# A change to a kernel

A Trainium2 kernel in raw Bass. Each change is traced through the code before it is run; then its result is given, and at the end why.

## The inputs

From the reference program:

~~~python
kernel_name = 'mk_gnn_preln_d4_gnn_r64_7e463f'
~~~

The reference program's inputs, by name, type and shape:

~~~text
x: float32 [100000, 64]
src: int32 [25000]
dst: int32 [25000]
edge_attr_16: float32 [25000, 16]
edge_attr_32: float32 [25000, 32]
edge_weight: float32 [25000]
L0_gnn_W_msg1: float32 [80, 16]
L0_gnn_b_msg1: float32 [16]
L0_gnn_W_skip1: float32 [64, 16]
L0_gnn_b_skip1: float32 [16]
L0_gnn_W_msg2: float32 [32, 16]
L0_gnn_b_msg2: float32 [16]
L0_gnn_W_skip2: float32 [16, 16]
L0_gnn_b_skip2: float32 [16]
L0_gnn_W_lin3: float32 [16, 64]
L0_gnn_b_lin3: float32 [64]
L1_gnn_W1: float32 [64, 160]
L1_gnn_b1: float32 [64]
L1_gnn_W2: float32 [64, 64]
L1_gnn_b2: float32 [64]
L1_gnn_w_ih: float32 [192, 64]
L1_gnn_w_hh: float32 [192, 64]
L1_gnn_b_ih: float32 [192]
L1_gnn_b_hh: float32 [192]
L2_gnn_W: float32 [11, 64, 64]
L2_gnn_bias: float32 [64]
L3_gnn_t: float32 [1]
~~~

## The kernel

This version passes the check below. Parts that the changes do not touch are left out, as marked.

~~~python
from contextlib import ExitStack, nullcontext
from math import comb, factorial
import concourse.bass as bass
from concourse import mybir
F32 = mybir.dt.float32
I32 = mybir.dt.int32
U32 = mybir.dt.uint32
ALU = mybir.AluOpType
ACT = mybir.ActivationFunctionType
AX = mybir.AxisListType
P = 128
N, D, E = 100000, 64, 25000
TILES = -(-E // P)
# ... lines 14 to 16 left out
BINS = 64
GROUP = 7
GROUPS = TILES // GROUP
# ... lines 20 to 22 left out
NP, NC = 125, 16
CHUNKS = N // (NP * NC)
assert CHUNKS % 2 == 0 and CHUNKS * NP * NC == N
class Stage:
# ... lines 27 to 30 left out
    def sb(self, name, shape, dt=F32):
        return self.ctx.enter_context(self.nc.sbuf_tensor(f"{self.name}_{name}", shape, dt))
# ... lines 33 to 37 left out
    def sem(self, name):
        self.sems.append(self.nc.alloc_semaphore(f"{self.name}_{name}"))
        return self.sems[-1]
# ... lines 41 to 46 left out
    def gate(self, eng, sem, value):
        eng.wait_ge(sem, value)
        if not isinstance(value, int):
            eng.sem_inc(self.passed, 1)
class Chain:
    def __init__(self, stage, eng, sem):
        self.stage, self.eng, self.sem, self.n, self.base = stage, eng, sem, 0, 0
    def link(self, ins):
        self.n += 1
        ins.then_inc(self.sem, 1)
        self.stage.gate(self.eng, self.sem, self.base + self.n)
def halves(eng, count, body):
    body(0, True, False)
    with eng.Fori(1, count - 1) as i:
        body(i, False, False)
    body(count - 1, False, True)
# ... lines 63 to 65 left out
    eng.affine_select(out=tile[:, :], in_=tile[:, :], compare_op=ALU.not_equal, fill=1.0, base=0,
                      pattern=[[-1, P]], channel_multiplier=1).then_inc(sem, 1)
SRC, DST, WGT, EA16, EA32, REC = 0, 1, 2, 3, 19, 52
NARROW = 4
def sort_edges(nc, name, width, key, ping, pong, inputs=None, table=None):
    st = Stage(nc, name)
# ... lines 72 to 78 left out
    base = st.sb("base", [P, BINS])
# ... lines 80 to 87 left out
    loaded, blank, consts, step, counted, summed = (st.sem(x) for x in ("loaded", "blank", "consts", "step", "counted", "summed"))
    staged = [st.sem(f"staged{h}") for h in (0, 1)]
    written = [st.sem(f"written{h}") for h in (0, 1)]
# ... lines 91 to 94 left out
    half = GROUPS // 2
    full, rest = E // TILES, E % TILES
# ... lines 97 to 154 left out
    def _(dve):
        ch = Chain(st, dve, step)
        link = ch.link
        dve.wait_ge(consts, 4)
        for n, (shift, bits) in enumerate(DIGITS):
# ... lines 160 to 175 left out
            ins = nc.vector.tensor_tensor(inbin[:, 1:], upto[:, 1:], upto[:, 0:BINS - 1], ALU.subtract)
# ... lines 177 to 187 left out
            def put(i, first, last):
                for h in (0, 1):
# ... lines 190 to 193 left out
                    nc.vector.tensor_copy(stage_r[h][:, :, :], rec[:, bass.ds(g, GROUP), :]).then_inc(staged[h], 1)
            halves(dve, half, put)
    st.close()
def broadcast(vector, partitions):
    return vector.rearrange("(a n) -> a n", a=1).to_broadcast([partitions, vector.shape[0]])
def by_chunk(table):
    return table[0:N, :].rearrange("(p c j) w -> p c j w", p=NP, c=CHUNKS)
class Norm:
    def __init__(self, st, nc):
# ... lines 203 to 233 stand in the diff
    parts = [(k, n, table, w) for k, (tables, w) in ins.items() for n, table in enumerate(tables)]
    tin = {k: [st.sb(f"in_{k}{h}", [NP, NC, w * len(ts)]) for h in (0, 1)] for k, (ts, w) in ins.items()}
    tout = {k: [st.sb(f"out_{k}{h}", [NP, NC, w]) for h in (0, 1)] for k, (_, w) in outs.items()}
    wt = st.sb("weights", [P, cols])
    bias = {k: st.sb(f"bias_{k}", [P, v.shape[0]]) for k, v in biases.items()}
    ident = st.sb("ident", [P, P])
    turned = [st.sb(f"turned{b}", [P, at_once, NP]) for b in (0, 1)]
    pturn = [st.ps(f"turn{b}", [P, 512]) for b in (0, 1)]
    banks = -(-at_once * cols // 512)
# ... lines 243 to 415 stand in the diff
def order_stage(nc, name, table, key, other, meta, zeroed_tables, degree=None):
    st = Stage(nc, name)
    keys, nxt, oth = (st.sb(n, [P, TILES], I32) for n in ("keys", "next", "other"))
    m = st.sb("meta", [P, META, TILES])
    mi = m[:, :, :].bitcast(U32)
    nextf, same, bumped = (st.sb(n, [P, TILES]) for n in ("next_f", "same", "bumped"))
    lastp = st.sb("last_partition", [P, 1])
    zero = st.sb("zero", [P, 4096])
    loaded, zeroed, set_, step, made, written = (
        st.sem(n) for n in ("loaded", "zeroed", "set", "step", "made", "written"))
    if degree is not None:
        key_a, nxt_a = st.sb("key_a", [P, TILES], I32), st.sb("next_a", [P, TILES], I32)
        after, deg, start, before = st.sb("after", [P, TILES]), st.sb("deg", [P, TILES]), st.sb("start", [P, 1]), st.sb("before", [1, P + 1])
# ... lines 429 to 434 left out
    for z in zeroed_tables:
        flat = z.rearrange("n w -> (n w)")
        size, at = flat.shape[0], 0
        while at < size:
            part = min(size - at, P * 4096) if size - at >= P else size - at
# ... lines 440 to 444 left out
    def _(pool):
        pool.memset(zero[:, :], 0.0).then_inc(zeroed, 1)
        pool.memset(lastp[:, :], 1.0).then_inc(zeroed, 1)
        pool.wait_ge(zeroed, 2)
        pool.affine_select(out=lastp[:, :], in_=lastp[:, :], compare_op=ALU.is_ge, fill=0.0, base=-(P - 1),
                           pattern=[[0, 1]], channel_multiplier=1).then_inc(zeroed, 1)
        if degree is not None:
            pool.iota(after[:, :], pattern=[[1, TILES]], base=1, channel_multiplier=TILES,
                      allow_small_or_imprecise_dtypes=True).then_inc(zeroed, 1)
# ... lines 454 to 490 left out
        ch = Chain(st, dve, step)
# ... lines 492 to 497 left out
        ch.link(nc.vector.scalar_tensor_tensor(out=bumped[:, :], in0=same[:, :], scalar=float(NO_ROW),
                                               in1=m[:, KEY, :], op0=ALU.mult, op1=ALU.add))
# ... lines 500 to 528 left out
    st = Stage(nc, "edge_features")
# ... lines 530 to 536 left out
    bias = st.sb("bias", [P, 32])
# ... lines 538 to 540 left out
    pout = st.ps("pout", [P, 512])
    zeroed, const, loaded_w, packed, turned, copied, multiplied, added = (
        st.sem(n) for n in ("zeroed", "const", "loaded_w", "packed", "turned", "copied", "multiplied", "added"))
    loaded = [st.sem(f"loaded{h}") for h in (0, 1)]
    stored = [st.sem(f"stored{h}") for h in (0, 1)]
    block = st.block()
    half = GROUPS // 2
# ... lines 548 to 559 left out
        def body(i, first, last):
            for h in (0, 1):
                if not first:
                    st.gate(sync, turned, 2 * i - 1 + h)
                sync.dma_start(attr[h][:, :, :], by_group(by_dst, 2 * i + h, EA16, EA16 + 48)).then_inc(loaded[h], 16)
# ... lines 565 to 622 left out
def edge_stage(nc, name, meta, gathers, gathered, width, setup, scatter=None, add=False):
    st = Stage(nc, name)
# ... lines 625 to 637 left out
    (const, loaded_m, idx_ready, to_ready, key_turned, same_made, values_ready, summed, copied, posted, cleared) = (
        st.sem(n) for n in ("const", "loaded_meta", "index_ready", "to_ready", "key_turned", "same_made",
                            "values_ready", "summed", "sum_copied", "posted", "cleared"))
    got = [st.sem(f"gathered{h}") for h in (0, 1)]
    put = [st.sem(f"scattered{h}") for h in (0, 1)]
    half = GROUPS // 2
    per = 16 * GROUP
    hook = setup(st, dict(m=m, rows=rows, values=values, sums=sums, got=got, values_ready=values_ready,
                          per=per * len(gathers), ident=ident, copied=copied, posted=posted, put=put, put_per=per, half=half))
# ... lines 647 to 686 left out
        def body(i, first, last):
            gather(i, 1, first)
            if scatter is not None:
                send(i, 0)
            if not last:
                gather(i + 1, 0, False)
            if scatter is not None:
                send(i, 1)
# ... lines 695 to 726 left out
        def body(i, first, last):
            for h in (0, 1):
                if h == 0:
                    turn_keys(i, 1, first)
                elif not last:
                    turn_keys(i + 1, 0, False)
                if "pe" in hook:
                    hook["pe"](pe, i, h, first)
                sum_up(i, h, first)
                if "pe_post" in hook:
                    hook["pe_post"](pe, i, h, first)
# ... lines 738 to 764 left out
    def _(dve):
# ... lines 766 to 780 left out
        def compare(i, h, first):
# ... lines 782 to 786 left out
            for row, mat in ((KEY, same), (PREV, carry)):
                ins = nc.vector.tensor_tensor(mat[h][:, :, :], turned,
# ... lines 789 to 791 left out
        def body(i, first, last):
            for h in (0, 1):
                if h == 0:
                    stage(i, 1, first)
                elif not last:
                    stage(i + 1, 0, False)
                compare(i, h, first)
                hook["values"](dve, i, h, first).then_inc(values_ready, 1)
                if scatter is not None:
                    stage_to(i, h, first)
            if "post" in hook:
                for h in (0, 1):
                    hook["post"](dve, i, h, first).then_inc(posted, 1)
# ... lines 805 to 807 left out
def conv_edges(nc, name, meta, p_table, eaw, agg):
    def setup(st, c):
        feat = [st.sb(f"feat{h}", [P, GROUP, 16]) for h in (0, 1)]
        arrived = [st.sem(f"feat_arrived{h}") for h in (0, 1)]
        def sync(eng, i, h, first):
            if not first:
                st.gate(eng, c["values_ready"], 2 * i - 1 + h)
            eng.dma_start(feat[h][:, :, :], by_group(eaw, 2 * i + h, 0, 16)).then_inc(arrived[h], 16)
        def values(dve, i, h, first):
            st.gate(dve, c["got"][h], (i + 1) * c["per"])
            st.gate(dve, arrived[h], (i + 1) * 16)
            return nc.vector.tensor_tensor(c["values"][h][:, :, :], c["rows"][h][:, :, :], feat[h][:, :, :], ALU.add)
        return {"sync": sync, "values": values}
    edge_stage(nc, name, meta, [(p_table, OTHER, 0, 16)], 16, 16, setup, scatter=agg)
def message_edges(nc, meta, h_table, ea32t, w1t, b1, w2t, b2, agg):
    def setup(st, c):
# ... lines 824 to 828 left out
        pt = st.ps("turn", [P, 1024])
        pm = st.ps("message", [P, 512])
        arrived = [st.sem(f"attr_arrived{h}") for h in (0, 1)]
        loaded_w, turned, moved, hidden, rectified, done = (
# ... lines 833 to 840 left out
        def sync(eng, i, h, first):
            if not first:
                st.gate(eng, hidden, 2 * i - 1 + h)
            eng.dma_start(attr[h][:, :], ea32t[:, bass.ds((2 * i + h) * (GROUP * P), GROUP * P)]).then_inc(arrived[h], 16)
        def pe(eng, i, h, first):
# ... lines 846 to 857 left out
            ins.then_inc(hidden, 1)
# ... lines 859 to 863 left out
            ins.then_inc(done, 1)
        def act(eng, i, h, first):
# ... lines 866 to 869 left out
            ins.then_inc(moved, 1)
# ... lines 871 to 873 left out
            for a, b in cuts:
                ins = nc.scalar.activation(zt[:, a:b], pt[0:D, a:b], ACT.Relu, bias=bias1[:, :])
            ins.then_inc(rectified, 1)
        def values(eng, i, h, first):
            st.gate(eng, done, 2 * i + h + 1)
            return nc.vector.tensor_tensor(c["values"][h][:, :, :], pm[:, 0:GROUP * D].rearrange("p (j w) -> p j w", w=D),
                                           bias2[:, None, :].to_broadcast([P, GROUP, D]), ALU.add)
        wait_w = lambda eng: eng.wait_ge(loaded_w, 16 * 5)
        return {"sync_start": sync_start, "sync": sync, "pe": pe, "pe_start": wait_w, "act_start": wait_w,
# ... lines 883 to 924 stand in the diff
def cheb_weights_stage(nc, w, taylor):
    st = Stage(nc, "cheb_weights")
    terms = w.shape[0]
    wk, v = st.sb("w", [D, terms, D]), st.sb("v", [D, terms, D])
    loaded, step, stored = st.sem("loaded"), st.sem("step"), st.sem("stored")
    block = st.block()
    @block.sync
    def _(sync):
        sync.dma_start(wk[:, :, :], w.rearrange("k i o -> i k o")).then_inc(loaded, 16)
        sync.wait_ge(step, terms * (terms + 1) // 2)
        sync.dma_start(taylor.rearrange("(k i) o -> i k o", i=D), v[:, :, :]).then_inc(stored, 16)
        sync.wait_ge(stored, 16)
    @block.vector
    def _(dve):
        ch = Chain(st, dve, step)
        dve.wait_ge(loaded, 16)
        for j in range(terms):
            for k in range(j, terms):
                c = (-1) ** (k - j) * comb(k, j) / factorial(k)
                if k == j:
                    ch.link(nc.vector.tensor_scalar(v[:, j, :], wk[:, k, :], c, None, ALU.mult))
                else:
                    ch.link(nc.vector.scalar_tensor_tensor(out=v[:, j, :], in0=wk[:, k, :], scalar=c, in1=v[:, j, :],
# ... lines 948 to 979 stand in the diff
SUBSTEPS, SERIES = 4, 20
EXPM_K = SUBSTEPS * SERIES
assert CHEB_K % 2 == 0 and EXPM_K % 2 == 0
LIST = 8
BODY = 2 * GROUP * P
BODIES = EP // BODY
ZERO_ROW = EP
def rounds(st, eng, bodies, body):
    with eng.Fori(0, BODIES) as i:
        with nullcontext() if isinstance(bodies, int) else eng.If(i < bodies):
            body(i)
def link_stage(nc, name, source, degree, info, bodies_in, meta, next_list, bodies_out):
    st = Stage(nc, name)
    first = degree is not None
    m = st.sb("meta", [P, META, TILES])
    mi = m[:, :, :].bitcast(U32)
    nxt, dst, same, low, last, pos, flag, tmp, rank = (
        st.sb(n, [P, TILES]) for n in ("next", "dst", "same", "low", "last", "pos", "flag", "tmp", "rank"))
    pointer, deg, std, npos = (st.sb(n, [P, TILES]) for n in ("pointer", "deg", "std", "npos"))
    at_node, at_dst, at_rank = (st.sb(n, [P, TILES], U32) for n in ("at_node", "at_dst", "at_rank"))
    pair, found = st.sb("pair", [P, TILES, 2]), st.sb("found", [P, TILES, 2])
# ... lines 1001 to 1008 left out
    starts, counted, total = st.sb("starts", [P, BODIES]), st.sb("counted", [P, BODIES]), st.sb("total", [P, 1])
    bodies_f, bodies_i, given = st.sb("bodies_f", [P, 1]), st.sb("bodies_i", [P, 1], I32), st.sb("given", [1, 1], I32)
    pranks, ptotals = st.ps("ranks", [P, TILES]), st.ps("totals", [P, TILES])
    loaded, const, step, staged, moved, moves, cleared, flagged, ranked, rooted, made, stored, asked, set_ = (
        st.sem(n) for n in ("loaded", "const", "step", "staged", "moved", "moves", "cleared", "flagged", "ranked",
# ... lines 1014 to 1016 left out
    def load(sync):
        if first:
            sync.dma_start(m[:, :, :], source).then_inc(loaded, 16)
            sync.dma_start(deg[:, :], degree.rearrange("(t p) -> p t", p=P)).then_inc(loaded, 16)
        else:
            rows = source[0:EP, :].rearrange("(t p) w -> p t w", p=P)
            for to, w in ((m[:, KEY, :], 0), (dst[:, :], 1), (m[:, WEIGHT, :], 2), (m[:, WEIGHT2, :], 3), (pointer[:, :], 4)):
                sync.dma_start(to, rows[:, :, w]).then_inc(loaded, 16)
            sync.dma_start(nxt[0:P - 1, :], rows[1:P, :, 0]).then_inc(loaded, 16)
            sync.dma_start(nxt[P - 1:P, 0:TILES - 1], rows[0:1, 1:TILES, 0]).then_inc(loaded, 16)
            sync.dma_start(given[:, :], bodies_in).then_inc(loaded, 16)
    def fill_and_store(sync):
        sync.dma_start(info.rearrange("(p n) w -> p n w", p=NP), blank_info[:, :, :]).then_inc(cleared, 16)
# ... lines 1030 to 1101 left out
        ch = Chain(st, dve, step)
        link, v = ch.link, nc.vector
# ... lines 1104 to 1155 left out
        ch.n, ch.base = after_head, bodies
# ... lines 1157 to 1194 left out
        pt, pr = st.ps("turn", [P, 1024]), st.ps("product", [P, 512])
        loaded_w, moved, tcopied, done = (st.sem(n) for n in ("loaded_w", "sums_turned", "turned_copied", "product_done"))
        stored = [st.sem(f"stored{h}") for h in (0, 1)]
# ... lines 1198 to 1214 left out
        def act_post(eng, i, h, first):
            g = 2 * i + h
            st.gate(eng, moved, g + 1)
            if not (first and h == 0):
                st.gate(eng, done, g)
            nc.scalar.activation(turned[:, :], pt[0:D, 0:GROUP * P], ACT.Copy).then_inc(tcopied, 1)
# ... lines 1221 to 1224 left out
        def post(eng, i, h, first):
            st.gate(eng, done, 2 * i + h + 1)
            if not first:
                st.gate(eng, c["put"][h], i * c["put_per"])
            return nc.vector.tensor_copy(sent[h][:, :, :], pr[:, 0:GROUP * D].rearrange("p (j w) -> p j w", w=D))
# ... lines 1230 to 1239 left out
    ch = Chain(st, dve, sem)
# ... lines 1241 to 1248 left out
        stored = [st.sem(f"stored{h}") for h in (0, 1)]
# ... lines 1250 to 1262 left out
        def post(eng, i, h, first):
            st.gate(eng, c["copied"], (2 * i + h + 1) * GROUP)
            if not first:
                st.gate(eng, c["put"][h], i * c["put_per"])
                st.gate(eng, stored[h], i * 16)
            return nc.vector.tensor_scalar(sent[h][:, :, :], c["sums"][h][:, :, :], coef[:, 1:2], None, ALU.mult)
# ... lines 1269 to 1274 left out
def tier_stage(nc, name, meta, bodies_in, before, tables, level, pairs, target, taylor=None, expm=None):
    st = Stage(nc, name)
# ... lines 1277 to 1280 left out
    two = lambda n, shape, dt=F32: [st.sb(f"{n}{h}", shape, dt) for h in (0, 1)]
# ... lines 1282 to 1289 left out
     turned_s, tcopied, product, checked, tested, level_ready, sent, put, placed, cstep) = (st.sem(n) for n in (
         "const", "loaded", "staged", "gathered", "key_turned", "same_made", "values_ready", "summed", "sum_copied",
         "stored", "step", "cleared", "scaled", "sums_turned", "turned_copied", "product", "checked", "tested",
         "level_ready", "sent", "put", "placed", "coef_step"))
    placed_free = st.sem("added")
# ... lines 1295 to 1297 left out
        pt = st.ps("turn", [P, 1024])
        kept = sums
# ... lines 1300 to 1304 left out
        kept = two("term", [P, GROUP, D])
        n_loads = 5
    pr = st.ps("product", [P, 512])
    weight = WEIGHT2 if taylor is not None else WEIGHT
    block = st.block()
    per = 2 * GROUP * 16
# ... lines 1311 to 1341 left out
            def body(i):
                c = n * bodies + i
                for h in (0, 1):
                    if taylor is not None:
                        st.gate(sync, copied, c * (2 * GROUP) + (h + 1) * GROUP)
                    else:
                        st.gate(sync, scaled, c * 2 + (h + 1))
                    sync.dma_start(by_group(into, 2 * i + h, 0, D), kept[h][:, :, :]).then_inc(stored, 16)
# ... lines 1350 to 1361 left out
            def body(i):
                c = n * bodies + i
                st.gate(pool, staged, c + 1)
                for h in (0, 1):
                    for j in range(GROUP):
                        pool.indirect_dma_start(rows[h][:, j, :], None, source,
                                                bass.IndirectOffsetOnAxis(ap=index[h][:, j:j + 1], axis=0)).then_inc(got, 16)
# ... lines 1369 to 1523 left out
    x1, h1, agg3 = dram("x1", [N, D]), dram("h1", [N, D]), dram("agg3", [N, D])
# ... lines 1525 to 1547 left out
    x2, h2, h3 = dram("x2", [N, D]), dram("h2", [N, D]), dram("h3", [N, D])
# ... lines 1549 to 1579 left out
    for _ in range(SUBSTEPS):
# ... lines 1581 to 1591 left out
~~~

## The check

Each version is built for the chip and then run in the instruction-level simulator with its race detector on. The run must end, and the outputs must be finite and agree with the reference within bounds. A version can fail by a data race, a semaphore race, a deadlock, NaN or inf, wrong values, a read of memory that it has not written, or a refusal by the build. The simulator fills memory that was never written with NaN and refuses most reads of bytes that still belong to an earlier tile.

## Change 1, to the kernel above

~~~diff
--- before.py
+++ after.py
@@ -203,31 +203,51 @@
         self.st, self.nc = st, nc
         self.total = [st.sb(f"ln_total{h}", [NP, NC]) for h in (0, 1)]
         self.var = [st.sb(f"ln_var{h}", [NP, NC]) for h in (0, 1)]
-        self.std = [st.sb(f"ln_std{h}", [NP, NC]) for h in (0, 1)]
         self.centred = [st.sb(f"ln_centred{h}", [NP, NC, D]) for h in (0, 1)]
         self.square = [st.sb(f"ln_square{h}", [NP, NC, D]) for h in (0, 1)]
         self.eps = st.sb("ln_eps", [NP, 1])
         self.is_centred, self.is_squared, self.is_var, self.is_std = (
             st.sem(f"ln_{x}") for x in ("centred", "squared", "var", "std"))
-    def vector(self, ch, h, chunk, x, out):
-        nc, st, dve = self.nc, self.st, ch.eng
-        row = lambda t: t[:, :, None].to_broadcast([NP, NC, D])
+    def centre(self, ch, h, x):
+        nc = self.nc
         ch.link(nc.vector.tensor_reduce(self.total[h][:, :], x, AX.X, ALU.add))
         ch.link(nc.vector.tensor_scalar(self.total[h][:, :], self.total[h][:, :], -1.0 / D, None, ALU.mult))
-        nc.vector.tensor_tensor(self.centred[h][:, :, :], x, row(self.total[h]), ALU.add).then_inc(self.is_centred, 1)
-        st.gate(dve, self.is_squared, chunk + 1)
-        nc.vector.tensor_reduce(self.var[h][:, :], self.square[h][:, :, :], AX.X, ALU.add).then_inc(self.is_var, 1)
-        st.gate(dve, self.is_std, chunk + 1)
-        ch.link(nc.vector.reciprocal(self.std[h][:, :], self.std[h][:, :]))
+        return nc.vector.tensor_tensor(self.centred[h][:, :, :], x, per_node(self.total[h]), ALU.add).then_inc(self.is_centred, 1)
+    def square_up(self, act, i, h):
+        self.st.gate(act, self.is_centred, 2 * i + h + 1)
+        self.nc.scalar.activation(self.square[h][:, :, :], self.centred[h][:, :, :], ACT.Square).then_inc(self.is_squared, 1)
+    def variance(self, ch, i, h):
+        self.st.gate(ch.eng, self.is_squared, 2 * i + h + 1)
+        self.nc.vector.tensor_reduce(self.var[h][:, :], self.square[h][:, :, :], AX.X, ALU.add).then_inc(self.is_var, 1)
+    def root(self, act, i, h):
+        self.st.gate(act, self.is_var, 2 * i + h + 1)
+        self.nc.scalar.activation(self.var[h][:, :], self.var[h][:, :], ACT.Sqrt, bias=self.eps[:, :],
+                                  scale=1.0 / D).then_inc(self.is_std, 1)
+    def finish(self, ch, i, h, out):
+        nc = self.nc
+        self.st.gate(ch.eng, self.is_std, 2 * i + h + 1)
+        ch.link(nc.vector.reciprocal(self.var[h][:, :], self.var[h][:, :]))
         return nc.vector.scalar_tensor_tensor(out=out, in0=self.centred[h][:, :, :], scalar=0.0,
-                                              in1=row(self.std[h]), op0=ALU.max, op1=ALU.mult)
-    def scalar(self, act, h, chunk):
-        nc, st = self.nc, self.st
-        st.gate(act, self.is_centred, chunk + 1)
-        nc.scalar.activation(self.square[h][:, :, :], self.centred[h][:, :, :], ACT.Square).then_inc(self.is_squared, 1)
-        st.gate(act, self.is_var, chunk + 1)
-        nc.scalar.activation(self.std[h][:, :], self.var[h][:, :], ACT.Sqrt, bias=self.eps[:, :],
-                             scale=1.0 / D).then_inc(self.is_std, 1)
+                                              in1=per_node(self.var[h]), op0=ALU.max, op1=ALU.mult)
+def per_node(t):
+    return t[:, :, None].to_broadcast([NP, NC, D])
+def slots(eng, phases, pair=None):
+    half = CHUNKS // 2
+    def two(i):
+        if pair is not None:
+            pair(i)
+        for h in (0, 1):
+            for lag, f in phases:
+                chunk = 2 * i + h - lag if isinstance(i, int) else 0
+                back = (h - lag) // 2
+                if 0 <= chunk < CHUNKS:
+                    f(i - -back if back else i, (h - lag) % 2)
+    two(0)
+    two(1)
+    with eng.Fori(2, half) as i:
+        two(i)
+    for i in range(half, half + -(-max(lag for lag, _ in phases) // 2)):
+        two(i)
 def node_stage(nc, name, ins, outs, units, at_once, cols, weights, biases, setup):
     st = Stage(nc, name)
     steps = units // at_once
@@ -243,173 +263,192 @@
     pout = [st.ps(f"product{b}", [P, banks * 512]) for b in (0, 1)]
     zeroed, const, loaded_w, step = (st.sem(x) for x in ("zeroed", "const", "loaded_w", "dve_step"))
     loaded = [st.sem(f"loaded{h}") for h in (0, 1)]
-    stored = [st.sem(f"stored{h}") for h in (0, 1)]
-    ready, moved, copied, done, used, finished = (
-        st.sem(x) for x in ("source_ready", "transposed", "copied", "multiplied", "product_used", "chunk_done"))
-    hook = setup(st, tin, tout, bias)
+    stored = {k: [st.sem(f"stored_{k}{h}") for h in (0, 1)] for k in outs}
+    ready, moved, copied, done, used = (
+        st.sem(x) for x in ("source_ready", "transposed", "copied", "multiplied", "product_used"))
+    def arrived(eng, i, h):
+        st.gate(eng, loaded[h], (i + 1) * (16 * len(parts)))
+    def writable(eng, k, i, h):
+        if not (isinstance(i, int) and i == 0):
+            st.gate(eng, stored[k][h], i * 16)
+    def product(s, eng, i, h):
+        st.gate(eng, done, (2 * i + h) * steps + (s + 1))
+        return pout[(h * steps + s) % 2][0:NP, 0:at_once * cols]
+    hook = setup(st, tin=tin, tout=tout, bias=bias, arrived=arrived, writable=writable, product=product, used=used, ready=ready)
     block = st.block()
     half = CHUNKS // 2
     src = hook["source"]
-    def chunk_done(n):
-        return (finished, n) if "vector_post" in hook else (used, n * steps)
     @block.gpsimd
     def _(pool):
         pool.memset(wt[:, :], 0.0).then_inc(zeroed, 1)
-        if "eps" in hook:
-            pool.memset(hook["eps"][:, :], 1e-5).then_inc(zeroed, 1)
+        if hook["norm"]:
+            pool.memset(hook["norm"].eps[:, :], 1e-5).then_inc(zeroed, 1)
         identity(st, pool, ident, const)
+    blanks = 2 if hook["norm"] else 1
     @block.sync
     def _(sync):
-        pool_sets = 2 if "eps" in hook else 1
-        sync.wait_ge(zeroed, pool_sets)
+        sync.wait_ge(zeroed, blanks)
         for r, c, a in weights:
             sync.dma_start(wt[r:r + a.shape[0], c:c + a.shape[1]], a).then_inc(loaded_w, 16)
         for k, v in biases.items():
             sync.dma_start(bias[k][:, :], broadcast(v, P)).then_inc(loaded_w, 16)
-        def load(i, h, first):
-            if not first:
-                st.gate(sync, *chunk_done(2 * i - 1 + h))
+        def load(i, h):
+            chunk = 2 * i + h
+            if not (isinstance(i, int) and i == 0):
+                st.gate(sync, hook["inputs_read"], chunk - 1)
+                if hook["turns_inputs"]:
+                    st.gate(sync, moved, chunk * steps - steps)
             for k, n, table, w in parts:
-                sync.dma_start(tin[k][h][:, :, n * w:(n + 1) * w], by_chunk(table)[:, bass.ds(2 * i + h, 1), :, :]
+                sync.dma_start(tin[k][h][:, :, n * w:(n + 1) * w], by_chunk(table)[:, bass.ds(chunk, 1), :, :]
                                .rearrange("p c j w -> p (c j) w")).then_inc(loaded[h], 16)
-        def body(i, first, last):
-            for h in (0, 1):
-                load(i, h, first)
-        halves(sync, half, body)
+        slots(sync, [(0, load)])
     @block.scalar
     def _(act):
-        act.wait_ge(zeroed, 2 if "eps" in hook else 1)
-        def copies(i, h, first, last):
-            for s in range(steps):
+        act.wait_ge(zeroed, blanks)
+        def copy(s):
+            def f(i, h):
                 n = (2 * i + h) * steps + s
                 b = (h * steps + s) % 2
                 st.gate(act, moved, n + 1)
-                if not (first and h * steps + s < 2):
+                if not (isinstance(n, int) and n < 2):
                     st.gate(act, done, n - 1)
                 nc.scalar.activation(turned[b][:, :, :], pturn[b][:, 0:at_once * NP].rearrange("p (u n) -> p u n", n=NP),
                                      ACT.Copy).then_inc(copied, 1)
-        def store(i, h):
-            st.gate(act, *chunk_done(2 * i + h + 1))
-            for k, (table, w) in outs.items():
-                act.dma_start(by_chunk(table)[:, bass.ds(2 * i + h, 1), :, :].rearrange("p c j w -> p (c j) w"),
-                              tout[k][h][:, :, :]).then_inc(stored[h], 16)
-        def body(i, first, last):
+            return f
+        def store(k):
+            def f(i, h):
+                st.gate(act, hook["written"][k][0], 2 * i + h + 1)
+                act.dma_start(by_chunk(outs[k][0])[:, bass.ds(2 * i + h, 1), :, :].rearrange("p c j w -> p (c j) w"),
+                              tout[k][h][:, :, :]).then_inc(stored[k][h], 16)
+            return f
+        slots(act, hook["scalar"](act, [copy(s) for s in range(steps)])
+              + [(lag, store(k)) for k, (_, lag) in hook["written"].items()])
+        for k in outs:
             for h in (0, 1):
-                if "act_pre" in hook:
-                    hook["act_pre"](act, i, h)
-                copies(i, h, first, last)
-                if "act_post" in hook:
-                    hook["act_post"](act, i, h)
-                store(i, h)
-        halves(act, half, body)
-        for h in (0, 1):
-            act.wait_ge(stored[h], 16 * len(outs) * half)
+                act.wait_ge(stored[k][h], 16 * half)
     @block.tensor
     def _(pe):
         pe.wait_ge(const, 2)
         pe.wait_ge(loaded_w, 16 * (len(weights) + len(biases)))
-        def turn(i, h, s, first):
+        def turn(i, h, s):
             n = (2 * i + h) * steps + s
             b = (h * steps + s) % 2
             if s == 0:
-                if ready is not None and "vector_pre" in hook:
+                if hook["turns_inputs"]:
+                    arrived(pe, i, h)
+                else:
                     st.gate(pe, ready, 2 * i + h + 1)
-                else:
-                    st.gate(pe, loaded[h], (i + 1) * 16 * len(parts))
-            if not (first and h * steps + s < 2):
+            if not (isinstance(n, int) and n < 2):
                 st.gate(pe, copied, n - 1)
             for u in range(at_once):
                 ins_ = nc.tensor.transpose(pturn[b][:, u * NP:(u + 1) * NP], src(h, s * at_once + u), ident[0:NP, 0:NP])
             ins_.then_inc(moved, 1)
-        def multiply(i, h, s, first):
+        def multiply(i, h, s):
             n = (2 * i + h) * steps + s
             b = (h * steps + s) % 2
             st.gate(pe, copied, n + 1)
-            if not (first and h * steps + s < 2):
+            if not (isinstance(n, int) and n < 2):
                 st.gate(pe, used, n - 1)
             for u in range(at_once):
                 ins_ = nc.tensor.matmul(pout[b][0:NP, u * cols:(u + 1) * cols], turned[b][:, u, :], wt[:, :],
                                         start=True, stop=True)
             ins_.then_inc(done, 1)
-        def body(i, first, last):
-            for h in (0, 1):
-                turn(i, h, 0, first)
-                for s in range(steps):
-                    if s + 1 < steps:
-                        turn(i, h, s + 1, first)
-                    multiply(i, h, s, first)
-        halves(pe, half, body)
+        def work(i, h):
+            turn(i, h, 0)
+            for s in range(steps):
+                if s + 1 < steps:
+                    turn(i, h, s + 1)
+                multiply(i, h, s)
+        slots(pe, [(0, work)])
     @block.vector
     def _(dve):
         ch = Chain(st, dve, step)
-        dve.wait_ge(zeroed, 2 if "eps" in hook else 1)
         dve.wait_ge(loaded_w, 16 * (len(weights) + len(biases)))
         if "vector_start" in hook:
             hook["vector_start"](dve)
-        def body(i, first, last):
-            ch.n, ch.base = 0, i * body.links
-            for h in (0, 1):
-                st.gate(dve, loaded[h], (i + 1) * 16 * len(parts))
-                if not first:
-                    st.gate(dve, stored[h], i * 16 * len(outs))
-                if "vector_pre" in hook:
-                    hook["vector_pre"](ch, i, h).then_inc(ready, 1)
-                for s in range(steps):
-                    n = (2 * i + h) * steps + s
-                    b = (h * steps + s) % 2
-                    st.gate(dve, done, n + 1)
-                    hook["vector_step"](ch, i, h, s, pout[b][0:NP, 0:at_once * cols]).then_inc(used, 1)
-                if "vector_post" in hook:
-                    st.gate(dve, used, (2 * i + h + 1) * steps)
-                    hook["vector_post"](ch, i, h).then_inc(finished, 1)
-            body.links = ch.n
-        body.links = 0
-        halves(dve, half, body)
+        marks = []
+        def pair(i):
+            if isinstance(i, int) and i <= 2:
+                marks.append(ch.n)
+            elif not isinstance(i, int):
+                per = ch.n - marks[1]
+                ch.n, ch.base = 0, i * per + (marks[1] - per)
+                marks[2:] = [per]
+            else:
+                if i == half:
+                    ch.n, ch.base = marks[1] + marks[2] * (half - 1), 0
+        slots(dve, hook["vector"](ch), pair)
     st.close()
 def projection_stage(nc, name, ins, p_table, q_table, w_msg, w_skip, b_skip, per_unit, normed):
     width = P // per_unit
-    def setup(st, tin, tout, bias):
+    def setup(st, tin, tout, bias, arrived, writable, product, used, ready):
         hid = [st.sb(f"hidden{h}", [NP, NC, width]) for h in (0, 1)]
         flat = [t[:, :, :].rearrange("p j w -> p (j w)") for t in hid]
-        at_once = 4 if normed else 2
-        hook = {"source": lambda h, u: flat[h][:, u * P:(u + 1) * P]}
-        if normed:
-            ln = Norm(st, nc)
-            hook["eps"] = ln.eps
-            hook["act_pre"] = lambda act, i, h: ln.scalar(act, h, 2 * i + h)
-            hook["vector_pre"] = lambda ch, i, h: ln.vector(ch, h, 2 * i + h, tin["x"][h][:, :, :], hid[h][:, :, :])
-        else:
-            def pre(ch, i, h):
+        steps, at_once = (2, 4) if normed else (1, 2)
+        put = st.sem("outputs_made")
+        ln = Norm(st, nc) if normed else None
+        def vector(ch):
+            def centre(i, h):
+                arrived(ch.eng, i, h)
+                ln.centre(ch, h, tin["x"][h][:, :, :])
+            def finish(i, h):
+                ln.finish(ch, i, h, hid[h][:, :, :]).then_inc(ready, 1)
+            def hidden(i, h):
+                arrived(ch.eng, i, h)
                 ch.link(nc.vector.tensor_tensor(hid[h][:, :, :], tin["agg"][h][:, :, :], tin["q"][h][:, :, :], ALU.add))
-                return nc.vector.tensor_scalar(hid[h][:, :, :], hid[h][:, :, :], 0.0, None, ALU.max)
-            hook["vector_pre"] = pre
-        def step(ch, i, h, s, prod):
-            m = at_once * per_unit
-            o = prod.rearrange("p (j w) -> p j w", w=32)
-            nc.vector.tensor_copy(tout["p"][h][:, s * m:(s + 1) * m, :], o[:, :, 0:16])
-            return nc.vector.tensor_tensor(tout["q"][h][:, s * m:(s + 1) * m, :], o[:, :, 16:32],
-                                           bias["skip"][0:NP, None, :].to_broadcast([NP, m, 16]), ALU.add)
-        hook["vector_step"] = step
-        return hook
+                nc.vector.tensor_scalar(hid[h][:, :, :], hid[h][:, :, :], 0.0, None, ALU.max).then_inc(ready, 1)
+            def take(i, h):
+                m = at_once * per_unit
+                for k in ("p", "q"):
+                    writable(ch.eng, k, i, h)
+                for s in range(steps):
+                    o = product(s, ch.eng, i, h).rearrange("p (j w) -> p j w", w=32)
+                    nc.vector.tensor_copy(tout["p"][h][:, s * m:(s + 1) * m, :], o[:, :, 0:16])
+                    nc.vector.tensor_tensor(tout["q"][h][:, s * m:(s + 1) * m, :], o[:, :, 16:32],
+                                            bias["skip"][0:NP, None, :].to_broadcast([NP, m, 16]), ALU.add).then_inc(used, 1)
+                st.gate(ch.eng, used, (2 * i + h + 1) * steps)
+                ch.eng.sem_inc(put, 1)
+            return [(0, centre), (1, finish), (0, lambda i, h: ln.variance(ch, i, h)), (2, take)] if normed else [(0, hidden), (1, take)]
+        def scalar(act, copies):
+            if normed:
+                return ([(0, lambda i, h: ln.square_up(act, i, h))] + [(1, f) for f in copies]
+                        + [(0, lambda i, h: ln.root(act, i, h))])
+            return [(0, f) for f in copies]
+        last = 2 if normed else 1
+        return {"source": lambda h, u: flat[h][:, u * P:(u + 1) * P], "norm": ln, "turns_inputs": False, "vector": vector,
+                "scalar": scalar, "inputs_read": ln.is_centred if normed else ready, "written": {"p": (put, last), "q": (put, last)}}
     weights = [(k * width, k * 32 + c, a) for k in range(per_unit) for c, a in ((0, w_msg), (16, w_skip))]
     node_stage(nc, name, ins, {"p": (p_table, 16), "q": (q_table, 16)}, NC // per_unit, 4 if normed else 2,
                32 * per_unit, weights, {"skip": b_skip}, setup)
 def lin3_stage(nc, x, agg, q, w_lin3, b_lin3, x1, h1):
-    def setup(st, tin, tout, bias):
+    def setup(st, tin, tout, bias, arrived, writable, product, used, ready):
         ln = Norm(st, nc)
         hid = [st.sb(f"hidden{h}", [NP, NC, 16]) for h in (0, 1)]
+        part = [st.sb(f"part{h}", [NP, NC, D]) for h in (0, 1)]
         flat = [t[:, :, :].rearrange("p j w -> p (j w)") for t in hid]
-        def pre(ch, i, h):
-            ch.link(nc.vector.tensor_tensor(tout["x1"][h][:, :, :], tin["x"][h][:, :, :],
-                                            bias["lin3"][0:NP, None, :].to_broadcast([NP, NC, D]), ALU.add))
-            return nc.vector.tensor_tensor(hid[h][:, :, :], tin["agg"][h][:, :, :], tin["q"][h][:, :, :], ALU.add)
-        def step(ch, i, h, s, prod):
-            part = tout["x1"][h][:, :, :].rearrange("p j w -> p (j w)")
-            return nc.vector.tensor_tensor(part, part, prod, ALU.add)
-        return {"source": lambda h, u: flat[h][:, u * P:(u + 1) * P], "eps": ln.eps, "vector_pre": pre,
-                "vector_step": step,
-                "act_post": lambda act, i, h: ln.scalar(act, h, 2 * i + h),
-                "vector_post": lambda ch, i, h: ln.vector(ch, h, 2 * i + h, tout["x1"][h][:, :, :], tout["h1"][h][:, :, :])}
+        added, ended = st.sem("x_and_bias"), st.sem("h1_made")
+        def vector(ch):
+            def prepare(i, h):
+                arrived(ch.eng, i, h)
+                nc.vector.tensor_tensor(hid[h][:, :, :], tin["agg"][h][:, :, :], tin["q"][h][:, :, :], ALU.add).then_inc(ready, 1)
+                nc.vector.tensor_tensor(part[h][:, :, :], tin["x"][h][:, :, :],
+                                        bias["lin3"][0:NP, None, :].to_broadcast([NP, NC, D]), ALU.add).then_inc(added, 1)
+            def add_up(i, h):
+                writable(ch.eng, "x1", i, h)
+                prod = product(0, ch.eng, i, h)
+                st.gate(ch.eng, added, 2 * i + h + 1)
+                nc.vector.tensor_tensor(tout["x1"][h][:, :, :].rearrange("p j w -> p (j w)"),
+                                        part[h][:, :, :].rearrange("p j w -> p (j w)"), prod, ALU.add).then_inc(used, 1)
+                st.gate(ch.eng, used, 2 * i + h + 1)
+                ln.centre(ch, h, tout["x1"][h][:, :, :])
+            def finish(i, h):
+                writable(ch.eng, "h1", i, h)
+                ln.finish(ch, i, h, tout["h1"][h][:, :, :]).then_inc(ended, 1)
+            return [(0, prepare), (1, add_up), (2, finish), (1, lambda i, h: ln.variance(ch, i, h))]
+        return {"source": lambda h, u: flat[h][:, u * P:(u + 1) * P], "norm": ln, "turns_inputs": False, "vector": vector,
+                "scalar": lambda act, copies: ([(0, f) for f in copies] + [(1, lambda i, h: ln.square_up(act, i, h)),
+                                                                             (1, lambda i, h: ln.root(act, i, h))]),
+                "inputs_read": added, "written": {"x1": (used, 1), "h1": (ended, 2)}}
     node_stage(nc, "lin3", {"x": ([x], D), "agg": ([agg], 16), "q": ([q], 16)}, {"x1": (x1, D), "h1": (h1, D)}, 2, 2, 512,
                [(16 * k, D * k, w_lin3) for k in range(8)], {"lin3": b_lin3}, setup)
 KEY, PREV, LAST, OWN, OTHER, WEIGHT, WEIGHT2, META = range(8)
@@ -883,42 +922,64 @@
                 "act": act, "vector_start": wait_w, "values": values}
     edge_stage(nc, "messages", meta, [(h_table, OTHER, 0, D), (h_table, OWN, D, D)], P, D, setup, scatter=agg)
 def gru_stage(nc, x1, h1, agg, w_iht, w_hht, b_ih, b_hh, x2, h2):
-    def setup(st, tin, tout, bias):
+    def setup(st, tin, tout, bias, arrived, writable, product, used, ready):
         ln = Norm(st, nc)
         gates = [st.sb(f"gates{h}", [NP, NC, 4 * D]) for h in (0, 1)]
         new = [st.sb(f"new{h}", [NP, NC, D]) for h in (0, 1)]
-        mix = [st.sb(f"mix{h}", [NP, NC, D]) for h in (0, 1)]
+        rest = [st.sb(f"rest{h}", [NP, NC, D]) for h in (0, 1)]
+        kept = [st.sb(f"kept{h}", [NP, NC, D]) for h in (0, 1)]
         both = st.sb("bias_both", [NP, 4 * D])
-        opened, pre, tanhed, bstep, stepped = (st.sem(n) for n in ("gates_open", "new_before", "new_done", "bias_step", "steps_seen"))
+        flipped, opened, pre, tanhed, bstep, read, mixed, ended = (st.sem(n) for n in (
+            "z_flipped", "gates_open", "new_before", "new_done", "bias_step", "inputs_read", "x2_made", "h2_made"))
         def vector_start(dve):
             ch = Chain(st, dve, bstep)
             ch.link(nc.vector.tensor_tensor(both[:, 0:2 * D], bias["ih"][0:NP, 0:2 * D], bias["hh"][0:NP, 0:2 * D], ALU.add))
             ch.link(nc.vector.tensor_copy(both[:, 2 * D:3 * D], bias["ih"][0:NP, 2 * D:3 * D]))
             ch.link(nc.vector.tensor_copy(both[:, 3 * D:4 * D], bias["hh"][0:NP, 2 * D:3 * D]))
-        def step(ch, i, h, s, prod):
-            return nc.vector.tensor_tensor(gates[h][:, 4 * s:4 * s + 4, :], prod.rearrange("p (u w) -> p u w", u=4),
-                                           both[:, None, :].to_broadcast([NP, 4, 4 * D]), ALU.add)
-        def act_post(act, i, h):
-            chunk = 2 * i + h
-            st.gate(act, stepped, chunk + 1)
-            nc.scalar.activation(gates[h][:, :, 0:2 * D], gates[h][:, :, 0:2 * D], ACT.Sigmoid).then_inc(opened, 1)
-            st.gate(act, pre, chunk + 1)
-            nc.scalar.activation(new[h][:, :, :], new[h][:, :, :], ACT.Tanh).then_inc(tanhed, 1)
-            ln.scalar(act, h, chunk)
-        def post(ch, i, h):
-            dve, chunk, g = ch.eng, 2 * i + h, gates[h]
-            dve.sem_inc(stepped, 1)
-            st.gate(dve, opened, chunk + 1)
-            ch.link(nc.vector.tensor_tensor(new[h][:, :, :], g[:, :, 0:D], g[:, :, 3 * D:4 * D], ALU.mult))
-            nc.vector.tensor_tensor(new[h][:, :, :], new[h][:, :, :], g[:, :, 2 * D:3 * D], ALU.add).then_inc(pre, 1)
-            st.gate(dve, tanhed, chunk + 1)
-            ch.link(nc.vector.tensor_tensor(mix[h][:, :, :], tin["state"][h][:, :, 0:D], new[h][:, :, :], ALU.subtract))
-            ch.link(nc.vector.tensor_tensor(mix[h][:, :, :], mix[h][:, :, :], g[:, :, D:2 * D], ALU.mult))
-            ch.link(nc.vector.tensor_tensor(mix[h][:, :, :], mix[h][:, :, :], new[h][:, :, :], ALU.add))
-            ch.link(nc.vector.tensor_tensor(tout["x2"][h][:, :, :], mix[h][:, :, :], tin["x1"][h][:, :, :], ALU.add))
-            return ln.vector(ch, h, chunk, tout["x2"][h][:, :, :], tout["h2"][h][:, :, :])
-        return {"source": lambda h, u: tin["state"][h][:, u, :], "eps": ln.eps, "vector_start": vector_start,
-                "vector_step": step, "act_post": act_post, "vector_post": post}
+        def vector(ch):
+            def gather_gates(steps):
+                def f(i, h):
+                    for s in steps:
+                        nc.vector.tensor_tensor(gates[h][:, 4 * s:4 * s + 4, :],
+                                                product(s, ch.eng, i, h).rearrange("p (u w) -> p u w", u=4),
+                                                both[:, None, :].to_broadcast([NP, 4, 4 * D]), ALU.add).then_inc(used, 1)
+                return f
+            def open_gates(i, h):
+                g, chunk = gates[h], 2 * i + h
+                arrived(ch.eng, i, h)
+                st.gate(ch.eng, opened, chunk + 1)
+                ch.link(nc.vector.tensor_tensor(new[h][:, :, :], g[:, :, 0:D], g[:, :, 3 * D:4 * D], ALU.mult))
+                nc.vector.tensor_tensor(new[h][:, :, :], new[h][:, :, :], g[:, :, 2 * D:3 * D], ALU.add).then_inc(pre, 1)
+                ch.link(nc.vector.tensor_tensor(kept[h][:, :, :], tin["state"][h][:, :, 0:D], g[:, :, D:2 * D], ALU.mult))
+                nc.vector.tensor_tensor(kept[h][:, :, :], kept[h][:, :, :], tin["x1"][h][:, :, :], ALU.add).then_inc(read, 1)
+            def mix(i, h):
+                chunk = 2 * i + h
+                writable(ch.eng, "x2", i, h)
+                st.gate(ch.eng, tanhed, chunk + 1)
+                st.gate(ch.eng, read, chunk + 1)
+                ch.link(nc.vector.tensor_tensor(new[h][:, :, :], new[h][:, :, :], rest[h][:, :, :], ALU.mult))
+                nc.vector.tensor_tensor(tout["x2"][h][:, :, :], new[h][:, :, :], kept[h][:, :, :], ALU.add).then_inc(mixed, 1)
+                st.gate(ch.eng, mixed, chunk + 1)
+                ln.centre(ch, h, tout["x2"][h][:, :, :])
+            def finish(i, h):
+                writable(ch.eng, "h2", i, h)
+                ln.finish(ch, i, h, tout["h2"][h][:, :, :]).then_inc(ended, 1)
+            return [(1, gather_gates((0, 1))), (2, mix), (1, gather_gates((2, 3))), (2, lambda i, h: ln.variance(ch, i, h)),
+                    (1, open_gates), (2, finish)]
+        def scalar(act, copies):
+            def open_gates(i, h):
+                chunk = 2 * i + h
+                st.gate(act, used, (chunk + 1) * len(copies))
+                nc.scalar.activation(rest[h][:, :, :], gates[h][:, :, D:2 * D], ACT.Sigmoid, scale=-1.0).then_inc(flipped, 1)
+                st.gate(act, flipped, chunk + 1)
+                nc.scalar.activation(gates[h][:, :, 0:2 * D], gates[h][:, :, 0:2 * D], ACT.Sigmoid).then_inc(opened, 1)
+            def tanh(i, h):
+                st.gate(act, pre, 2 * i + h + 1)
+                nc.scalar.activation(new[h][:, :, :], new[h][:, :, :], ACT.Tanh).then_inc(tanhed, 1)
+            return [(1, copies[2]), (1, copies[3]), (2, lambda i, h: ln.square_up(act, i, h)), (1, open_gates),
+                    (2, lambda i, h: ln.root(act, i, h)), (0, copies[0]), (0, copies[1]), (1, tanh)]
+        return {"source": lambda h, u: tin["state"][h][:, u, :], "norm": ln, "turns_inputs": True, "vector_start": vector_start,
+                "vector": vector, "scalar": scalar, "inputs_read": read, "written": {"x2": (mixed, 2), "h2": (ended, 2)}}
     node_stage(nc, "gru", {"state": ([h1, agg], D), "x1": ([x1], D)}, {"x2": (x2, D), "h2": (h2, D)}, NC, 4, 4 * D,
                [(0, 0, w_hht[:, 0:2 * D]), (0, 3 * D, w_hht[:, 2 * D:3 * D]), (D, 0, w_iht)],
                {"ih": b_ih, "hh": b_hh}, setup)
@@ -948,32 +1009,47 @@
                                                            op0=ALU.mult, op1=ALU.add))
     st.close()
 def cheb_stage(nc, x2, h2, agg, info, w0, bias_, h3, out):
-    def setup(st, tin, tout, bias):
+    def setup(st, tin, tout, bias, arrived, writable, product, used, ready):
         ln = Norm(st, nc)
         flat = [t[:, :, :].rearrange("p j w -> p (j w)") for t in tin["h2"]]
+        part = [st.sb(f"part{h}", [NP, NC, D]) for h in (0, 1)]
         x3 = [st.sb(f"x3_{h}", [NP, NC, D]) for h in (0, 1)]
         root = [st.sb(f"root{h}", [NP, NC]) for h in (0, 1)]
         clamped, rooted = st.sem("degree_clamped"), st.sem("degree_rooted")
-        def act_pre(act, i, h):
+        read, ended, made = st.sem("inputs_read"), st.sem("h3_made"), st.sem("out_made")
+        steps = 2
+        def vector(ch):
+            def clamp(i, h):
+                arrived(ch.eng, i, h)
+                nc.vector.tensor_scalar(root[h][:, :], tin["info"][h][:, :, 1], 1.0, None, ALU.max).then_inc(clamped, 1)
+            def prepare(i, h):
+                st.gate(ch.eng, rooted, 2 * i + h + 1)
+                ch.link(nc.vector.reciprocal(root[h][:, :], root[h][:, :]))
+                ch.link(nc.vector.tensor_tensor(part[h][:, :, :], tin["agg"][h][:, :, :], per_node(root[h]), ALU.mult))
+                ch.link(nc.vector.tensor_tensor(part[h][:, :, :], part[h][:, :, :], tin["x2"][h][:, :, :], ALU.add))
+                nc.vector.tensor_tensor(part[h][:, :, :], part[h][:, :, :],
+                                        bias["cheb"][0:NP, None, :].to_broadcast([NP, NC, D]), ALU.add).then_inc(read, 1)
+            def add_up(i, h):
+                st.gate(ch.eng, read, 2 * i + h + 1)
+                for s in range(steps):
+                    cut = lambda t: t[h][:, 8 * s:8 * s + 8, :].rearrange("p j w -> p (j w)")
+                    nc.vector.tensor_tensor(cut(x3), cut(part), product(s, ch.eng, i, h), ALU.add).then_inc(used, 1)
+                st.gate(ch.eng, used, (2 * i + h + 1) * steps)
+                ln.centre(ch, h, x3[h][:, :, :])
+            def finish(i, h):
+                writable(ch.eng, "h3", i, h)
+                writable(ch.eng, "out", i, h)
+                ln.finish(ch, i, h, tout["h3"][h][:, :, :]).then_inc(ended, 1)
+                st.gate(ch.eng, ended, 2 * i + h + 1)
+                nc.vector.tensor_tensor(tout["out"][h][:, :, :], x3[h][:, :, :], tout["h3"][h][:, :, :], ALU.add).then_inc(made, 1)
+            return [(0, clamp), (1, add_up), (0, prepare), (2, finish), (1, lambda i, h: ln.variance(ch, i, h))]
+        def root_degree(act, i, h):
             st.gate(act, clamped, 2 * i + h + 1)
             nc.scalar.activation(root[h][:, :], root[h][:, :], ACT.Sqrt).then_inc(rooted, 1)
-        def pre(ch, i, h):
-            nc.vector.tensor_scalar(root[h][:, :], tin["info"][h][:, :, 1], 1.0, None, ALU.max).then_inc(clamped, 1)
-            st.gate(ch.eng, rooted, 2 * i + h + 1)
-            ch.link(nc.vector.reciprocal(root[h][:, :], root[h][:, :]))
-            ch.link(nc.vector.tensor_tensor(x3[h][:, :, :], tin["agg"][h][:, :, :],
-                                            root[h][:, :, None].to_broadcast([NP, NC, D]), ALU.mult))
-            ch.link(nc.vector.tensor_tensor(x3[h][:, :, :], x3[h][:, :, :], tin["x2"][h][:, :, :], ALU.add))
-            return nc.vector.tensor_tensor(x3[h][:, :, :], x3[h][:, :, :],
-                                           bias["cheb"][0:NP, None, :].to_broadcast([NP, NC, D]), ALU.add)
-        def step(ch, i, h, s, prod):
-            part = x3[h][:, 8 * s:8 * s + 8, :].rearrange("p j w -> p (j w)")
-            return nc.vector.tensor_tensor(part, part, prod, ALU.add)
-        def post(ch, i, h):
-            ch.link(ln.vector(ch, h, 2 * i + h, x3[h][:, :, :], tout["h3"][h][:, :, :]))
-            return nc.vector.tensor_tensor(tout["out"][h][:, :, :], x3[h][:, :, :], tout["h3"][h][:, :, :], ALU.add)
-        return {"source": lambda h, u: flat[h][:, u * P:(u + 1) * P], "eps": ln.eps, "vector_pre": pre, "vector_step": step,
-                "act_pre": act_pre, "act_post": lambda act, i, h: ln.scalar(act, h, 2 * i + h), "vector_post": post}
+        return {"source": lambda h, u: flat[h][:, u * P:(u + 1) * P], "norm": ln, "turns_inputs": True, "vector": vector,
+                "scalar": lambda act, copies: ([(0, lambda i, h: root_degree(act, i, h))] + [(0, f) for f in copies] + [(1, lambda i, h: ln.square_up(act, i, h)),
+                                                                             (1, lambda i, h: ln.root(act, i, h))]),
+                "inputs_read": read, "written": {"h3": (ended, 2), "out": (made, 2)}}
     node_stage(nc, "cheb", {"h2": ([h2], D), "x2": ([x2], D), "agg": ([agg], D), "info": ([info], 2)}, {"h3": (h3, D), "out": (out, D)},
                NC // 2, 4, 2 * D, [(0, 0, w0), (D, D, w0)], {"cheb": bias_}, setup)
 CHEB_K = 10
~~~

### Trace

1. Hunks in order.
- `Norm`: `std` is dropped and `var[h]` is reused in place. `vector`/`scalar` become `centre`, `square_up`, `variance`, `root`, `finish`. New `per_node` and the lagged scheduler `slots`.
- `node_stage`: `stored` is split per output. `finished` goes. `arrived`, `writable` and `product` are new. All engine bodies run under `slots`, and the chain base is set by `pair`.
- `projection_stage`: new semaphore `outputs_made`, lags 0/1/2 or 0/1.
- `lin3_stage`: new `part`, `added`, `ended`.
- `gru_stage`: `mix` buffers become `rest` and `kept`. Semaphores `flipped`, `read`, `mixed`, `ended` are added. Copies are split over lags.
- `cheb_stage`: new `part`, with `read`, `ended`, `made`.

2. `slots` arithmetic. CHUNKS = 100000/2000 = 50, half = 25. `two(0)` and `two(1)` are static, the loop runs i = 2..24, and the tail is i = 25 for lag 1 or 2, none for lag 0. Lag 1, h=0 gives back = -1, so f(i-1, 1); h=1 gives f(i, 0). Lag 2 gives f(i-1, h). At i=1 with lag 2 the chunks are 0 and 1 as plain ints, so `writable` skips. At i=2 they are 2 and 3, waiting for stored >= 16. The tail runs lag 1 for chunk 49 and lag 2 for 48 and 49. Every phase meets 50 chunks once.

3. Does the chain base drift? Let n0 be the links of `two(0)` and per those of `two(1)`. All lags are live from i=1, so per is also the loop's count. At i=2, base = 2*per + n0 - per = n0 + per, which is right. At i=25, `marks[1] + marks[2] * (half - 1)` = n0 + 24*per: one static trip plus 23 loop trips. Exact.

4. Norm buffers. Can `var[h]` be overwritten early? Reduce(c), root(c), reciprocal(c), then the multiply, are joined by `is_var`, `is_std` and a link. In every DVE list finish(c) precedes variance(c+2). In lin3, slot s runs add_up(s-1), finish(s-2), variance(s-1), the first and second on opposite halves. centre(c+2) comes after finish(c) everywhere. Square(c) on ACT overwrites what variance(c-2) read, and that read precedes centre(c), whose increment ACT waits for. VectorE is strict FIFO for such write-after-read; its read-after-writes all have waits.

5. The DVE wait on `zeroed` is removed. DVE reads neither `wt` nor `eps`. ACT, which reads eps, still has `act.wait_ge(zeroed, blanks)`, and blanks counts memsets 2 or 1 correctly. PE reaches `wt` through `loaded_w`.

6. Loads. Chunk c waits `inputs_read >= c-1`, meaning c-2 was consumed. For gru and cheb it also waits `moved >= (c-1)*steps`, all transposes of c-2. In gru `read` follows both uses of state and x1. In cheb `read` ends prepare, after clamp read info. Lin3's `added` follows the `agg`+`q` add in the same queue. Both arrived-waiters have passed before the next DMA raises `loaded[h]`, so no wait can be met by a mixture of loads, as the Trainium skill warns for shared DMA semaphores.

7. Stores. Each `stored[k][h]` has one DMA in flight, since the next needs `written`, whose producer first ran `writable`. Final value 16*25 = 400 matches. For p and q, `put` is a sequencer increment; could it fire before the copy ends? It follows `st.gate(ch.eng, used, (2 * i + h + 1) * steps)`, tied to the engine instruction, so it is safe.

8. Hidden buffers. Projection normed: finish(c) writes `hid` in slot c+1; take(c-2) in slot c waited on done, hence on its transposes. Unnormed: hidden(c) in slot c comes after take(c-2) in slot c-1. Lin3: prepare(c) follows add_up(c-2). Cheb `part`: prepare(c) in slot c comes after add_up(c-2) in slot c-1.

9. Deadlock, projection normed, slot c. DVE: centre c, finish c-1, variance c, take c-2. ACT: square c, copies c-1, root c, store c-2. Copies c-1 need ready from finish c-1, which needs root c-1, one slot back. Their done waits name multiplies of c-2, which need take c-3. Take c-2 needs the copies of slot c-1. No cycle. Lin3: copy c needs only prepare c; variance c-1 needs square c-1 after it; finish c-2 needs root from slot c-1. No cycle.

10. Deadlock, cheb: prepare c waits `rooted`, and root_degree is ACT's first item after clamp c. add_up c-1 comes earlier on DVE and needs copies of slot c-1 and `read` of c-1. Clear.

11. Deadlock, gru, slot c, steps 4. ACT: copy2,3(c-1), square(c-2), open(c-1), root(c-2), copy0,1(c), tanh(c-1), stores(c-2). DVE: gates01(c-1), mix(c-2), gates23(c-1), variance(c-2), open(c-1), finish(c-2).
- copy2(c-1) waits transpose 2, behind multiply 0 of c-1, whose used >= 4(c-1)-1 comes from gates23(c-2), a slot back. copy3 likewise.
- Multiplies 2 and 3 need gates01(c-1), first in the slot.
- mix(c-2) needs tanh from slot c-1. ACT open needs used >= 4c from gates23, before any DVE wait on `opened`.
- copy0(c) needs transpose 0(c), behind multiply 3(c-1); copy1(c) needs copied >= 4c from copy3(c-1). Load(c) needs open_gates(c-2), slot c-1.
The copies keep index order 0,1,2,3, so `copied` still counts correctly. First slot: copies 0 and 1 only; slot 50 runs 2 and 3 of chunk 49.

12. Gru memory and values. `rest` = sigmoid(-z) = 1-z, read before the in-place sigmoid through `flipped`. kept = state*z + x1; result new*(1-z)+kept equals the old formula. rest(c) is written after gates(c) in slot c+1, while mix(c-2) read it in slot c. DVE reads rest after `opened`, which follows `flipped`. `mix` waits `tanhed` and `read`. gates(c) overwrites after open_gates(c-2).

13. PSUM banks. Turn n waits copied >= n-1, multiply n waits used >= n-1, copy n waits done >= n-1. `product` picks `(h * steps + s) % 2`, the same as PE. Gru uses 2 + 4 banks. SBUF in gru is roughly 125 KiB of 208. All new operands are SBUF fp32, or one PSUM input with an SBUF one.

14. The body of `close` is left out; nothing printed makes it depend on the changed counts. The riskiest access is ACT's write of `rest[h]` against mix two chunks back, closed by `st.gate(act, used, (chunk + 1) * len(copies))`. Since steps 2 to 13 all close, the forecast is a pass, the remaining doubt being in unprinted builder rules.

Verdict before the run: it passes the check (chance of passing: 88 in 100).

### Result

The version failed with a data race.

~~~text
RaceCondition: Single-core race (core 0)
WRITE(cheb_x3_0) without proper synchronization with prior op READ(cheb_x3_0) which is DVE instruction #3950, but this WRITE is only synchronized with DVE instructions through #3949.
Prior Instruction I-15630 : DVE TensorTensor wait:S[cheb_h3_made]>=1 out=[dt.float32@cheb_out_out0_set:[[1024, 125], [1, 1024]]] in=[dt.float32@cheb_x3_0_set:[[1024, 125], [1, 1024]], dt.float32@cheb_out_h30_set:[[1024, 125], [1, 1024]]] op=AluOpType.add  update:S[cheb_out_made]++1
Current Instruction I-15637 : DVE TensorTensor wait:S[cheb_multiplied]>=5 out=[dt.float32@cheb_x3_0_set:[[1024, 125], [1, 512]]] in=[dt.float32@cheb_part0_set:[[1024, 125], [1, 512]], dt.float32@psum_set+1024:[[4096, 125], [1, 512]]] op=AluOpType.add  update:S[cheb_product_used]++1
~~~

## Trying a fix

The message names two VectorE instructions of the cheb stage. `finish(0)` reads `x3[0]` in its last add, DVE instruction #3950, and raises `made`. The later write is the first add of `add_up(2)`: its wait `multiplied >= 5` is `(2 * 1 + 0) * 2 + 1`. The newest own instruction that the queue has waited for is #3949, through `ended`. `add_up(2)` waits for `read >= 3`, raised by `prepare(2)` before `finish(0)`. Thus nothing covers the read, and queue order alone, on which step 4 relied, does not satisfy the detector. The rewritten `finish` and `add_up` leave `made` unwaited on VectorE before `x3[h]` is reused. A repair must supply `made >= chunk - 1` before `add_up` from chunk 2 on. Placed there, it leaves `finish` unblocked. The other printed buffer reuses already have such waits.

~~~diff
--- before.py
+++ after.py
@@ -1032,4 +1032,6 @@
             def add_up(i, h):
                 st.gate(ch.eng, read, 2 * i + h + 1)
+                if not (isinstance(i, int) and i == 0):
+                    st.gate(ch.eng, made, 2 * i + h - 1)
                 for s in range(steps):
                     cut = lambda t: t[h][:, 8 * s:8 * s + 8, :].rearrange("p j w -> p (j w)")
~~~

Before `add_up(n)` the count `n - 1` covers the final adds of chunks 0 to n-2, including the last read of the same `x3` half. `finish(n-2)` stands in slot n and `add_up(n)` in slot n+1, so no deadlock arises, and the next increment of `made` follows the wait. Chunks 0 and 1 skip it. No links or memory are added. The doubt left is a fault in cheb or in a later stage that this stop hid. Chance of passing: 87 in 100.

The patched version passed the check.

The pass confirms that the added wait on `made` removes the reported race, and shows no second fault behind it; the patched version was not run on a chip. The patch cures the fault by real ordering. It gives up only that `add_up` may start before the `out` add of two chunks earlier has completed; the lags of the change stay. The try says that a repair must put a wait before `add_up`, but one for `made >= chunk + 1` at the end of `finish`, after the `out` add, would cover the same read.

## Why change 1 failed

The rule comes from the message: a VectorE write over bytes that an earlier VectorE instruction reads needs a wait or an explicit drain that covers that reader; queue order does not count.

In the old kernel the first write of `x3` followed the linked reciprocal, whose wait covered the earlier read.

On a chip, harm is unlikely (not run): the Trainium skill calls VectorE strict FIFO, measures staleness only for reads after writes, and says that one intervening op removes that, and here variance(1) and clamp(3) intervene.

The trace in hindsight. Step 4 laid down the false rule: "VectorE is strict FIFO for such write-after-read". Queue order was taken as enough for the race detector. Step 8 then tracked cheb's `part` and the hidden buffers but never `x3`, which no step visited. Step 10 looked at `add_up` for deadlock only. Step 14 named ACT's write of `rest[h]` as the riskiest access and said that steps 2 to 13 all close, which step 4 did not.

The printed code shows the gap: in `add_up` the first write of `x3` comes before any `ch.link`. The other overwrites checked again have a covering wait. `centre` in the normed projection, for instance, writes `centred` only after two links, and each link waits for a DVE completion later than the old reader.

The counts of steps 2, 3 and 11 stand on recount, and the patched version leaves them as they were.

To carry over. When a raw Bass pipeline is re-lagged and a buffer's last reader and next writer share VectorE, name for each overwrite the semaphore wait that covers the last reader, because the race detector does not accept queue order. Check first the phases that write before their first linked instruction.
